# A change to a kernel

A Trainium2 kernel in raw Bass for eight cores. Each change is traced through the code before it is run; then its result is given, and at the end why.

## The inputs

From the reference program:

~~~python
kernel_name = 'mk_adj_preln_d2_adj_r2_b9fc50'
~~~

The reference program's inputs, by name, type and shape, before any split over the cores:

~~~text
x: float32 [8, 1024, 128]
adj: float32 [8, 1024, 1024]
L0_gnn_fc_w: float32 [128, 1024]
L0_gnn_fc_b: float32 [1024]
L0_gnn_q_w: float32 [128, 1]
L0_gnn_q_b: float32 [1]
L0_gnn_k_w: float32 [128, 1]
L0_gnn_k_b: float32 [1]
L0_gnn_fp_w: float32 [1024, 128]
L0_gnn_fp_b: float32 [128]
L1_gnn_w_se: float32 [3, 128]
L1_gnn_b_se: float32 [3]
L1_gnn_conv1_w: float32 [128, 128, 1]
L1_gnn_bn1_g: float32 [128]
L1_gnn_bn1_b: float32 [128]
L1_gnn_bn1_m: float32 [128]
L1_gnn_bn1_v: float32 [128]
L1_gnn_conv2_w: float32 [128, 128, 17]
L1_gnn_bn2_g: float32 [128]
L1_gnn_bn2_b: float32 [128]
L1_gnn_bn2_m: float32 [128]
L1_gnn_bn2_v: float32 [128]
L1_gnn_w_msg: float32 [128, 128]
L1_gnn_b_msg: float32 [128]
L1_gnn_w_ih: float32 [384, 256]
L1_gnn_b_ih: float32 [384]
L1_gnn_w_hh: float32 [384, 128]
L1_gnn_b_hh: float32 [384]
~~~

## The kernel

This version passes the check below. Parts that the changes do not touch are left out, as marked.

~~~python
import math
from contextlib import ExitStack
import numpy as np
import concourse.bass as bass
from concourse import mybir
F32 = mybir.dt.float32
F32R = mybir.dt.float32r
ALU = mybir.AluOpType
ACT = mybir.ActivationFunctionType
AX = mybir.AxisListType
CORES = 8
P = 128
N, D, H, S = 1024, 128, 8, 3
T = N // P
HALF = N // 2
QUARTER = N // 4
W = D + 1
# ... lines 18 to 30 left out
PARTS = ((0, 5), (5, T))
FIRST_PARTS = ((0, T // 2), (T // 2, T))
JOBS = [(0, *part) for part in FIRST_PARTS] + [(h, 0, T) for h in range(1, H - 2)] + [(h, *part) for part in PARTS for h in (H - 2, H - 1)]
JOB_OF_HEAD = [[job[0] for job in JOBS].index(h) for h in range(H)]
JOBS_DONE = (len(JOBS) - 2, len(JOBS))
ROWS_PROD, ROWS_SQ_N, ROWS_SQ_M = (0, 4), (32, 2), (64, 2)
FEATURES = 96
# ... lines 38 to 47 stand in the diff
for _name, _cols in (("kq_w", 2), ("ident", P), ("fcb", H), ("qk_b", 2), ("bn", 8), ("b_gate", 6), ("b_dist", 2),
                     ("dist_scale", 2), ("minus_lo", 2), ("fp_b", D), ("b_msg", D)):
# ... lines 50 to 52 left out
VEC_FIRST = VEC["fp_b"][0]
# ... lines 54 to 59 left out
def build(nc, x, adj_t_in, fc_t_in, fp_in, vecs_in, late_in, raw_in, out, r_dram):
    with ExitStack() as ctx:
        def sb(name, shape, dt=F32):
            return ctx.enter_context(nc.sbuf_tensor(name, shape, dt))
        def sem(name):
            return ctx.enter_context(nc.semaphore(name))
# ... lines 66 to 71 stand in the diff
        tap_sum_hi = sb("tap_sum_hi", [P, ODD_TAPS, D], F32R)
        kern_hi_tiles = sb("kern_hi_tiles", [P, T, N], F32R)
        msg_lo = sb("msg_lo", [P, T, D], F32R)
        msg_hi = sb("msg_hi", [P, T, D], F32R)
        h0_t = sb("h0_t", [P, N])
        x_conv_hi = sb("x_conv_hi", [P, N], F32R)
        with nc.sbuf_tensor("y", [P, T, D], F32) as y:
            pass
        pair_hi, pair_lo = sb("pair_hi", [P, PLANE], F32R), sb("pair_lo", [P, PLANE], F32R)
        with nc.sbuf_tensor("values0", [P, T, W], F32) as values0, nc.sbuf_tensor("values1", [P, T, W], F32) as values1:
            pass
        values = [values0, values1]
        h1_hi, h1_lo = sb("h1_hi", [P, T * W], F32R), sb("h1_lo", [P, T * W], F32R)
        with nc.sbuf_tensor("values2", [P, T, W], F32) as values2:
# ... lines 86 to 88 left out
        with nc.sbuf_tensor("r_row0", [P, N], F32) as r_row0:
            pass
        feat = sb("feat", [P, P, T], F32R)
        with nc.sbuf_tensor("r_row1", [P, N], F32) as r_row1:
            pass
# ... lines 94 to 100 stand in the diff
        p_col = sb("p_col", [P, T, H])
        v_col = sb("v_col", [P, T, H])
# ... lines 103 to 108 left out
        w_kq, w_val = w_all[:, 0:KQ], w_all[:, KQ:].rearrange("p (h d) -> p h d", h=2)
        kq_sum_rep = sb("kq_sum_rep", [P, P])
# ... lines 111 to 117 stand in the diff
        ones = sb("ones", [P, P])
        minus_half = sb("minus_half", [P, T])
# ... lines 120 to 122 left out
        with nc.sbuf_tensor("fc_t", [P, H, D], F32) as fc_t, nc.sbuf_tensor("fp", [P, H, D], F32) as fp:
# ... lines 124 to 129 left out
        w_ih_lo = sb("w_ih_lo", [P, 2, 3 * D], F32R)
        conv_hi = sb("conv_hi", [P, 2, PLANE], F32R)
        conv_lo = sb("conv_lo", [P, 2, PLANE], F32R)
        bn_minus = sb("bn_minus", [P, 1])
        nmp_hi, nmp_lo = dist_l, dist_r
        x_conv_lo = sb("x_conv_lo", [P, N], F32R)
        h0_hi, h0_lo = (buf.rearrange("p e i -> p (e i)")[:, 0:N] for buf in (conv_hi, conv_lo))
        w_val_hi, w_val_lo = x_conv_hi[:, 0:(H - 2) * D], x_conv_lo[:, 0:(H - 2) * D]
        layer1 = sb("layer1", [P, 3, N])
        x1 = layer1[:, 0, :].rearrange("p (t d) -> p t d", t=T)
        h1 = layer1[:, 1, :].rearrange("p (t d) -> p t d", t=T)
        h1_t = layer1[:, 2, :]
        raw = layer1[:, :, :].rearrange("p k n -> p (k n)")[:, 0:RAW_COLS]
        taps_raw, ih_raw = raw[:, 0:TAPS * D], raw[:, TAPS * D:RAW_COLS]
        kern = [ring[:, m, :] for m in range(T)]
        msg_dist = ring[:, 12:14, :].rearrange("p k n -> p (k n)")[:, 0:T * MSG_COLS].rearrange("p (t c) -> p t c", t=T)
        msg, coords = msg_dist[:, :, 0:D], msg_dist[:, :, D:MSG_COLS].rearrange("p t c -> p c t")
        sums_at = ring[:, 13, N - (S + 1) * T:N]
        squares, sq = sums_at[:, 0:S * T].rearrange("p (c t) -> p c t", c=S), sums_at[:, S * T:(S + 1) * T]
        tap_sum = h0_t.rearrange("p (k o) -> p k o", o=D)
        taps = taps_raw.rearrange("p (k o) -> p k o", o=D)
        feat_l, feat_r = feat[:, 0:4 * S + 4, :], feat[:, SIDE:SIDE + 4 * S + 4, :]
        kern_hi = [kern_hi_tiles[:, m, :] for m in range(T)]
# ... lines 153 to 159 stand in the diff
        step, kept = ring[:, 0, :], ring[:, 1, :]
        out_t = ring[:, 2, :]
# ... lines 162 to 171 left out
        def vec(name):
            return vecs[:, VEC[name][0]:VEC[name][1]]
        ident, bn = vec("ident"), vec("bn").rearrange("p (l v) -> p l v", l=2)
        b_gate_in = vec("b_gate").rearrange("p (s g) -> p s g", s=2)
        b_dist, dist_scale, minus_lo = vec("b_dist"), vec("dist_scale"), vec("minus_lo")
        w_msg, conv1_w, w_dist, w_hh = (late[:, a:b] for a, b in (LATE["w_msg"], LATE["conv1"], LATE["w_dist"],
                                                                 LATE["w_hh"]))
        banks = ctx.enter_context(nc.psum_tensor("banks", [P, 8, HALF], F32))
# ... lines 180 to 182 left out
        slot_b = bank_pair(6)
        r0_ps = [banks[:, 2, :], banks[:, 5, :]]
        w_kq_ps, bias_ps = banks[:, 5, :].rearrange("p (h c) -> p h c", h=H), banks[:, 4, 0:H]
        w_first_ps = banks[:, 0, 0:2 * D]
        kt_ps, km_ps = banks[0:H, 0, 2 * P:3 * P], banks[:, 0, 3 * P:3 * P + H]
# ... lines 188 to 193 stand in the diff
        msg_banks = [banks[:, b, 0:3 * MSG_COLS].rearrange("p (k c) -> p k c", k=3) for b in (6, 7, 2)]
        sums_ps = [banks[:, b, :].rearrange("p (e i) -> p e i", e=2) for b in (3, 6)]
        odd_ps = [banks[:, b, 0:WIDE] for b in (0, 7)]
        dist_ps = [bank_pair(1), bank_pair(4)]
# ... lines 198 to 205 stand in the diff
            return o_ps[j % 2][:, i // 3, (i % 3) * W:(i % 3 + 1) * W]
        x_loaded = [sem(f"x_loaded{i}") for i in range(2)]
        vecs_loaded = [sem(f"vecs_loaded{i}") for i in range(2)]
# ... lines 209 to 212 left out
        kq_sum_rep_ready, fp_acc_ready = sem("kq_sum_rep_ready"), sem("fp_acc_ready")
        ln_shift_ready = sem("ln_shift_ready")
        w_product, bout_product = sem("w_product"), sem("bout_product")
# ... lines 216 to 234 left out
        tile_filled, tile_used = sem("tile_filled"), sem("tile_used")
        rden_ready, head_added, y_ready = sem("rden_ready"), sem("head_added"), sem("y_ready")
        x_half_ready, y_tanh_ready, x1_ready = sem("x_half_ready"), sem("y_tanh_ready"), sem("x1_ready")
        h1_turned, h1_t_ready = sem("h1_turned"), sem("h1_t_ready")
        h1_biased_ready = sem("h1_biased_ready")
        x1_blocks_ready, x1_t_loaded = sem("x1_blocks_ready"), sem("x1_t_loaded")
        w_msg_dist_ready, b_diag_ready, b_coord_product = sem("w_msg_dist_ready"), sem("b_diag_ready"), sem("b_coord_product")
        b_msg_dist_ready, feat_clear = sem("b_msg_dist_ready"), sem("feat_clear")
        squares_ready, sq_ready, feat_hi_ready, feat_ready = sem("squares_ready"), sem("sq_ready"), sem("feat_hi_ready"), sem("feat_ready")
        feat_turned, dist_ready = sem("feat_turned"), sem("dist_ready")
        conv1_product, conv_raw_ready = sem("conv1_product"), sem("conv_raw_ready")
        conv_filled, conv_hi_ready, conv_lo_ready = sem("conv_filled"), sem("conv_hi_ready"), sem("conv_lo_ready")
        msg_product, msg_added, msg_ready = sem("msg_product"), sem("msg_added"), sem("msg_ready")
        dist_product, kern_ready, masked_ready = sem("dist_product"), sem("kern_ready"), sem("masked_ready")
        msg_hi_ready, msg_split = sem("msg_hi_ready"), sem("msg_split")
        kern_hi_ready, kern_split = sem("kern_hi_ready"), sem("kern_split")
# ... lines 251 to 256 left out
        h1_hi_ready, h1_split = sem("h1_hi_ready"), sem("h1_split")
        w_hh_hi_ready, w_hh_split = sem("w_hh_hi_ready"), sem("w_hh_split")
        gate_h_product, gate_r_product = sem("gate_h_product"), sem("gate_r_product")
        gate_z_product, gate_n_product = sem("gate_z_product"), sem("gate_n_product")
        gh_ready, r_ready, rgh_ready = sem("gh_ready"), sem("r_ready"), sem("rgh_ready")
# ... lines 262 to 268 stand in the diff
            return buf[:, i * HALF:(i + 1) * HALF]
        def tile_slot(j, t):
            return (T * j + t) % RING
        def token_columns(part):
            return slice(PARTS[part][0] * P, PARTS[part][1] * P)
        def pieces(part):
            a, b = PARTS[part][0] * P, PARTS[part][1] * P
# ... lines 276 to 282 stand in the diff
            return T * 2 * (h // 2) + T * (t // (T // 2)) + 2 * (t % (T // 2)) + h % 2 + 1
        blk = ctx.enter_context(nc.Block())
        def load_x(eng, part):
            span = slice(*LN_PARTS[0][part])
            eng.dma_start(x_in[:, span, :], x[:, span, :]).then_inc(x_loaded[part], 16)
        @blk.sync
        def _(sp):
            load_x(sp, 0)
            sp.dma_start(vecs[:, 0:VEC_FIRST], vecs_in[:, 0:VEC_FIRST]).then_inc(vecs_loaded[0], 16)
            for i in range(2):
                sp.dma_start(half(fc_t.rearrange("p h i -> p (h i)"), i), half(fc_t_in, i)).then_inc(fc_loaded[i], 16)
            sp.dma_start(fp.rearrange("p h d -> p (h d)"), fp_in).then_inc(fp_loaded, 16)
            sp.dma_start(vecs[:, VEC_FIRST:], vecs_in[:, VEC_FIRST:]).then_inc(vecs_loaded[1], 16)
            for i in range(T // 2):
                sp.dma_start(adj_t[:, 2 * i:2 * i + 2, :], adj_t_in[:, 2 * i:2 * i + 2, :]).then_inc(adj_loaded[i], 16)
            sp.wait_ge(r_stored, 16)
            for h in range(1, H):
                if h >= R_ROWS:
                    sp.wait_ge(tile_filled, T * JOB_OF_HEAD[h - R_ROWS + 1])
                sp.dma_start(r_row[h % R_ROWS][:, :], r_dram[h:h + 1, :].to_broadcast([P, N]))\
                  .then_inc(r_loaded[h % R_ROWS], 16)
# ... lines 304 to 316 stand in the diff
            for i in range(len(gate_z_pieces)):
                sp.wait_ge(out_stored[i], 16)
        @blk.gpsimd
        def _(pool):
            pool.memset(ones[:, :], 1.0).then_inc(consts_ready, 1)
            pool.memset(minus_half[:, :], -0.5).then_inc(consts_ready, 1)
            def rstd(layer, part):
                s, span = ln[layer], slice(*LN_PARTS[layer][part])
                pool.wait_ge(s["s_mv"], part + 1)
                pool.tensor_scalar(s["var"][:, span], s["mv"][:, span, 1], EPS, None, ALU.add).then_inc(s["s_var"], 1)
# ... lines 327 to 332 left out
            pool.wait_ge(vecs_loaded[0], 16)
            pool.tensor_scalar(bn_tmp[:, :, 0], bn[:, :, 3], EPS, None, ALU.add).then_inc(bn_step, 1)
# ... lines 335 to 338 left out
            pool.tensor_copy(w_msg_dist[:, D:MSG_COLS], w_dist[:, 0:S]).then_inc(w_msg_dist_ready, 1)
# ... lines 340 to 348 left out
        def _(pe):
# ... lines 350 to 382 left out
            def pair_values(k):
# ... lines 384 to 386 left out
                cols = slice(k // 2 * 2 * D, (k // 2 + 1) * 2 * D)
# ... lines 388 to 421 left out
            pe.transpose(kt_ps, k_part[:, :], ident).then_inc(k_part_turned, 1)
            other_value_weights(6, H)
            pe.wait_ge(k_diag_ready, 1)
            pe.matmul(km_ps, ones[0:H, :], k_diag[:, :], start=True, stop=True).then_inc(k_max_spread, 1)
# ... lines 426 to 431 left out
            def turn_query_rows():
                pe.wait_ge(r_col_ready, 1)
                pe.wait_ge(values_ready, T)
# ... lines 435 to 447 stand in the diff
                    pe.wait_ge(values_ready, T * H)
                a, b = PARTS[part]
                for t in range(a, b):
                    last = pe.transpose(block(h1_turn_ps[part], t - a), h1[:, t, :], ident)
                last.then_inc(h1_turned, 1)
            def attend(j, side):
                h, first, end = JOBS[j]
# ... lines 455 to 458 left out
                for t in range(T):
# ... lines 460 to 467 left out
                    last.then_inc(tile_used, 1)
# ... lines 469 to 482 left out
            def messages(part):
                pe.wait_ge(h1_t_ready, part + 1)
                for a, b, g in MSG_GROUPS[part]:
                    for t in range(a, b):
                        last = pe.matmul(msg_banks[g][:, t - a, :], block(h1_t, t), w_msg_dist[:, :], start=True, stop=True)
                    last.then_inc(msg_product, 1)
            def first_conv(part):
                if part == 1:
                    pe.wait_ge(conv_hi_ready, 1)
                project(conv1_ps, conv1_w, part, P, conv1_product)
            def turn_features(part):
                pe.wait_ge(feat_clear, 3)
                pe.wait_ge(feat_ready, part + 1)
                a, b = PARTS[part]
                for t in range(a, b):
                    last = pe.transpose(block(turned_ps[part], t - a), feat.bitcast(F32)[:, :, t], ident)
                last.then_inc(feat_turned, 1)
            def convolve(i, side):
                at, odd_at = i * QUARTER, (-1, QUARTER - 2)[i]
                even, mixed, odd = sums_ps[i][:, 0, :], sums_ps[i][:, 1, :], odd_ps[i]
                def product(n, ps, w, v, first=False):
                    for work in side.get(n, ()):
                        work()
                    return pe.matmul(ps, w, v, start=first, stop=False, skip_group_check=True)
                n = 0
                for j in range(EVEN_TAPS):
                    for w in (conv2_hi, conv2_lo):
                        product(n, even, w[:, 2 * j, :], conv_hi[:, 0, at + j:at + j + QUARTER], n == 0)
                        n += 1
                for j in range(1, ODD_TAPS + 1):
                    for w in (conv2_hi, conv2_lo):
                        product(n, odd, w[:, 2 * j - 1, :], conv_hi[:, 1, odd_at + j:odd_at + j + WIDE], n == 2 * EVEN_TAPS)
                        n += 1
                pe.wait_ge(conv_lo_ready, i + 1)
                for j in range(EVEN_TAPS):
                    product(n, even, conv2_hi[:, 2 * j, :], conv_lo[:, 0, at + j:at + j + QUARTER])
                    n += 1
                for j in range(1, ODD_TAPS + 1):
                    product(n, odd, conv2_hi[:, 2 * j - 1, :], conv_lo[:, 1, odd_at + j:odd_at + j + WIDE])
                    n += 1
                pe.wait_ge(pads_ready, 2)
                pe.wait_ge(tap_sum_split, 1)
                pe.wait_ge(pair_hi_ready, i + 1)
                for j in range(EVEN_TAPS):
                    for hi in (True, False):
                        w = (conv2_hi if hi else conv2_lo)[:, 0, :] if j == 0 else (tap_sum_hi if hi else tap_sum_lo)[:, j - 1, :]
                        product(n, mixed, w, pair_hi[:, at + j:at + j + QUARTER])
                        n += 1
                pe.wait_ge(pair_split, i + 1)
                for j in range(EVEN_TAPS):
                    w = conv2_hi[:, 0, :] if j == 0 else tap_sum_hi[:, j - 1, :]
                    last = product(n, mixed, w, pair_lo[:, at + j:at + j + QUARTER])
                    n += 1
                last.then_inc(conv2_product, 1)
            def distances(m):
                if m == 0:
                    pe.wait_ge(dist_ready, 4)
                elif m == 1:
                    pe.wait_ge(conv_hi_ready, 2)
                else:
                    pe.wait_ge(kern_ready, m - 1)
                for i in range(2):
                    last = pe.matmul(half(dist_ps[m % 2], i), block(dist_l, m), half(dist_r, i), start=True, stop=True)
                last.then_inc(dist_product, 1)
            def pass_messages(m):
# ... lines 548 to 559 stand in the diff
                                         stop=(m == T - 1 and n == len(terms) - 1), skip_group_check=True)
                if m == T - 1:
# ... lines 562 to 584 left out
            pe.wait_ge(h1_t_ready, 1)
            pe.wait_ge(head_added, JOBS_DONE[0])
            first_conv(0)
            messages(0)
            pe.wait_ge(conv_filled, 1)
# ... lines 590 to 606 stand in the diff
            gate(gate_n_ps, from_in(2, 0), from_in(2, 1), gate_n_product, by_halves=True)
            for i, (cols, slot) in enumerate(gate_z_pieces):
                if i == 2:
                    pe.wait_ge(gh_ready, 1)
                terms = hidden(1) + from_in(1, 0) + from_in(1, 1)
# ... lines 612 to 615 left out
        def _(act):
            def copy(dst, src):
                return act.activation(dst, src, ACT.Copy)
# ... lines 619 to 626 left out
            copy(w_kq.rearrange("p (i h) -> p h i", i=2), w_kq_ps[:, :, 0:2]).then_inc(w_kq_ready, 1)
            act.wait_ge(h0_turned, 1)
            act.activation(half(h0_t, 0), half(slot_b, 0), ACT.Relu).then_inc(h0_t_ready[0], 1)
            act.wait_ge(w_product, 1)
            copy(w_val[:, 0:2, :].rearrange("p h d -> p (h d)"), w_first_ps).then_inc(w_val_ready, 1)
            act.wait_ge(w_product, 2)
            copy(w_rest[:, 0:4 * D], w_rest_ps[0]).then_inc(w_rest_ready, 1)
# ... lines 634 to 672 left out
            copy(h0_hi, h0_t[:, :]).then_inc(h0_hi_ready, 1)
            for k in range(-1, H - 2):
                if k >= 0:
                    scale_pair(k)
                else:
# ... lines 678 to 681 left out
                    copy(w_val_hi, w_rest).then_inc(w_val_hi_ready, 1)
                if k == 2:
                    act.wait_ge(bout_product, 1)
                    copy(b_msg_dist[:, D:MSG_COLS], b_coord_ps).then_inc(b_msg_dist_ready, 1)
                    copy(b_out[:, :], bout_ps).then_inc(b_out_ready, 1)
                    act.wait_ge(raw_loaded, 16)
                    copy(conv2_hi[:, :, :].rearrange("p k o -> p (k o)"), taps_raw).then_inc(split_hi_ready, 1)
                elif k == 3:
                    copy(w_ih_hi[:, :, :].rearrange("p i n -> p (i n)"), ih_raw).then_inc(split_hi_ready, 1)
                    act.wait_ge(late_loaded, 16)
                    copy(w_hh_hi[:, :], w_hh).then_inc(w_hh_hi_ready, 1)
            def tanh_y(part):
                act.wait_ge(head_added, JOBS_DONE[part])
                span = slice(*PARTS[part])
                act.activation(y_tanh[:, span, :], y[:, span, :], ACT.Tanh, scale=0.5).then_inc(y_tanh_ready, 1)
# ... lines 697 to 702 stand in the diff
                                      conv1_ps[:, cols].rearrange("p (i e) -> p e i", e=2), ACT.Relu,
                                      bias=bn_aff[:, 0, 1:2], scale=bn_aff[:, 0, 0:1])
# ... lines 705 to 710 left out
            def split_pairs_hi(part):
                a, b = token_columns(part).start // 2, token_columns(part).stop // 2
                act.wait_ge(pair_ready, part + 1)
                copy(pair_hi[:, EDGE + a:EDGE + b], pair_raw[:, a:b]).then_inc(pair_hi_ready, 1)
            def copy_features(part):
# ... lines 716 to 723 stand in the diff
            copy(tap_sum_hi[:, :, :], tap_sum).then_inc(tap_sum_hi_ready, 1)
            act.wait_ge(tile_filled, T * len(JOBS))
            act.activation(feat[:, :, :], ones[:, None, 0:T].to_broadcast([P, P, T]), ACT.Copy, scale=0.0).then_inc(feat_clear, 1)
            act.wait_ge(feat_clear, 1)
            act.activation(feat_l[:, Q_HI - 2:Q_HI, :], ones[:, None, 0:T].to_broadcast([P, 2, T]), ACT.Copy, scale=-0.5)
            act.activation(feat_r[:, Q_HI:Q_LO + 1, :], ones[:, None, 0:T].to_broadcast([P, 2, T]), ACT.Copy, scale=-0.5)\
# ... lines 730 to 735 stand in the diff
            conv_input_raw(0)
            for buf in (pair_hi, pair_lo):
                for at in (0, PLANE - EDGE):
                    last = act.activation(buf[:, at:at + EDGE], ones[:, 0:EDGE], ACT.Copy, scale=0.0)
# ... lines 740 to 755 stand in the diff
            def conv_hi_part(i):
                act.wait_ge(conv2_added, i + 1)
# ... lines 758 to 772 stand in the diff
            act.wait_ge(gate_h_product, 1)
            act.activation(gh_half[:, :], gate_h_ps, ACT.Identity, bias=b_gate[:, 2:3], scale=0.5).then_inc(gh_ready, 1)
# ... lines 775 to 782 left out
            for i, (cols, slot) in enumerate(gate_z_pieces):
                act.wait_ge(gate_z_product, i + 1)
                act.activation(z_gate[:, cols], slot, ACT.Tanh, bias=b_gate[:, 1:2], scale=0.5).then_inc(z_tanh_ready, 1)
        @blk.vector
        def _(dve):
# ... lines 788 to 822 left out
            dve.tensor_scalar(b_sum[:, :], bias_ps, qk_b_sum[:, 0:1], None, ALU.add).then_inc(b_sum_ready, 1)
            dve.wait_ge(h0_turned, 2)
            dve.tensor_scalar(half(h0_t, 1), half(slot_b, 1), 0.0, None, ALU.max).then_inc(h0_t_ready[1], 1)
# ... lines 826 to 835 left out
            dve.tensor_scalar(k_diag[:, :], ident[0:H, 0:H], k_max[:, 0:1], None, ALU.mult).then_inc(k_diag_ready, 1)
            dve.wait_ge(k_max_spread, 1)
            dve.wait_ge(b_sum_ready, 1)
            dve.tensor_tensor(q_shift[:, :], km_ps, b_sum[:, :], ALU.add).then_inc(q_shift_ready, 1)
            dve.wait_ge(q_shift_ready, 1)
            dve.tensor_tensor(r_col[:, :, :].rearrange("p h t -> p t h"), kq_sb[:, :, H:KQ],
                              q_shift[:, None, :].to_broadcast([P, T, H]), ALU.add).then_inc(q_shifted, 1)
            dve.wait_ge(q_shifted, 1)
            dve.tensor_scalar(r_col[:, :, :], r_col[:, :, :], 0.0, None, ALU.max).then_inc(q_ready, 1)
            dve.tensor_tensor(k_low[:, :, :], kq_sb[:, :, 0:H], km_ps[:, None, :].to_broadcast([P, T, H]), ALU.subtract)\
               .then_inc(k_low_ready, 1)
# ... lines 847 to 858 stand in the diff
                dve.tensor_tensor(y[:, :, :], y[:, :, :], b_out[:, None, :].to_broadcast([P, T, D]), ALU.add)\
                   .then_inc(y_ready, 1)
            def score_tiles(j):
                h, first, end = JOBS[j]
                cols = slice(first * P, end * P)
# ... lines 864 to 869 left out
                for t in range(T):
                    if j == 0 and t % 2 == 0:
                        dve.wait_ge(adj_loaded[t // 2], 16)
                    if T * j + t >= RING:
                        dve.wait_ge(tile_used, T * j + t + 1 - RING)
                    rows = r0_ps[j] if h == 0 else r_row[h % R_ROWS][:, cols]
                    dve.scalar_tensor_tensor(out=ring[:, tile_slot(j, t), cols], in0=rows,
                                             scalar=p_col[:, t, h:h + 1], in1=adj_t[:, t, cols], op0=ALU.max,
                                             op1=ALU.mult).then_inc(tile_filled, 1)
            def add_head(j):
                h, first, end = JOBS[j]
                blocks = end - first
                dve.wait_ge(tile_used, T * (j + 1))
# ... lines 883 to 899 left out
            def late_biases():
                dve.wait_ge(bn_step, 2)
                dve.tensor_tensor(bn_aff[:, :, 0], bn[:, :, 0], bn_tmp[:, :, 1], ALU.mult).then_inc(bn_step, 1)
                dve.wait_ge(bn_step, 3)
                dve.tensor_tensor(bn_tmp[:, :, 0], bn[:, :, 2], bn_aff[:, :, 0], ALU.mult).then_inc(bn_step, 1)
                dve.tensor_scalar(bn_minus[:, :], bn_aff[:, 1, 0:1], -1.0, None, ALU.mult)
                dve.wait_ge(bn_step, 4)
                dve.tensor_tensor(bn_aff[:, :, 1], bn[:, :, 1], bn_tmp[:, :, 0], ALU.subtract).then_inc(bias_ready, 1)
                dve.tensor_tensor(b_gate[:, 0:2], b_gate_in[:, 0, 0:2], b_gate_in[:, 1, 0:2], ALU.add)
# ... lines 909 to 915 stand in the diff
                dve.wait_ge(split_hi_ready, n + 1)
                dve.tensor_tensor(lo, whole, hi.bitcast(F32), ALU.subtract).then_inc(split_ready, 1)
            def first_output(part):
                span = slice(*PARTS[part])
                dve.wait_ge(y_tanh_ready, part + 1)
                dve.scalar_tensor_tensor(out=x1[:, span, :], in0=y_tanh[:, span, :], scalar=0.5,
                                         in1=x_in[:, span, :], op0=ALU.mult, op1=ALU.add).then_inc(x1_ready, 1)
                dve.wait_ge(x1_ready, part + 1)
                moments(1, x1, part)
            def split_conv_in(part):
                cols = slice(token_columns(part).start // 2, token_columns(part).stop // 2)
# ... lines 927 to 931 left out
                dve.tensor_tensor(conv_lo[:, :, padded], conv_raw[:, :, cols], conv_hi[:, :, padded].bitcast(F32),
                                  ALU.subtract).then_inc(conv_lo_ready, 1)
            def split_pairs_lo(part):
                cols = slice(token_columns(part).start // 2, token_columns(part).stop // 2)
# ... lines 936 to 939 left out
            def sum_taps():
                dve.wait_ge(values_ready, T * H)
                dve.tensor_tensor(tap_sum, taps[:, 2:TAPS:2, :], taps[:, 1:TAPS:2, :], ALU.add).then_inc(tap_sum_ready, 1)
# ... lines 943 to 946 left out
            def messages(part):
                dve.wait_ge(b_msg_dist_ready, 2)
                for a, b, g in MSG_GROUPS[part]:
                    dve.wait_ge(msg_product, g + 1)
                    dve.tensor_tensor(msg_dist[:, a:b, :], msg_banks[g][:, 0:b - a, :],
                                      b_msg_dist[:, None, :].to_broadcast([P, b - a, MSG_COLS]), ALU.add).then_inc(msg_added, 1)
            def features(part):
# ... lines 954 to 978 left out
                dve.tensor_tensor(q_lo, sums, q_hi.bitcast(F32), ALU.subtract).then_inc(feat_ready, 1)
            def rectify_messages():
                dve.wait_ge(msg_added, 3)
                dve.tensor_scalar(msg, msg, 0.0, None, ALU.max).then_inc(msg_ready, 1)
            def mask_kernel(m):
                dve.wait_ge(kern_ready, m + 1)
                dve.tensor_tensor(kern[m], kern[m], adj_t[:, m, :], ALU.mult).then_inc(masked_ready, 1)
            def split_messages():
                dve.wait_ge(msg_hi_ready, 1)
                dve.wait_ge(x1_ready, 2)
                dve.tensor_tensor(msg_lo[:, :, :], msg, msg_hi[:, :, :].bitcast(F32), ALU.subtract).then_inc(msg_split, 1)
# ... lines 990 to 995 stand in the diff
                x_even, x_odd = (half(x_conv, i).rearrange("p (i e) -> p e i", e=2)[:, e, :] for e in range(2))
                part = conv_part
                dve.wait_ge(conv2_product, i + 1)
                if i == 1:
                    dve.wait_ge(conv2_added, 1)
                dve.wait_ge(h1_biased_ready, 1)
                dve.scalar_tensor_tensor(out=part, in0=sums_ps[i], scalar=scale, in1=h1_biased[:, i], op0=ALU.mult,
                                         op1=ALU.add).then_inc(conv_mixed, 1)
                dve.wait_ge(conv_mixed, 2 * i + 1)
                dve.scalar_tensor_tensor(out=part[:, 1, :], in0=sums_ps[i][:, 0, :], scalar=minus, in1=part[:, 1, :],
                                         op0=ALU.mult, op1=ALU.add).then_inc(conv_mixed, 1)
                dve.scalar_tensor_tensor(out=x_even, in0=odd[:, i:i + QUARTER], scalar=scale, in1=part[:, 0, :],
                                         op0=ALU.mult, op1=ALU.add)
                dve.wait_ge(conv_mixed, 2 * i + 2)
                dve.scalar_tensor_tensor(out=x_odd, in0=odd[:, i + 1:i + 1 + QUARTER], scalar=minus, in1=part[:, 1, :],
                                         op0=ALU.mult, op1=ALU.add).then_inc(conv2_added, 1)
            def conv_lo_part(i):
                dve.wait_ge(x_conv_hi_ready, i + 1)
                dve.scalar_tensor_tensor(out=half(x_conv_lo, i), in0=half(x_conv, i), scalar=0.0,
                                         in1=half(x_conv_hi, i).bitcast(F32), op0=ALU.max,
                                         op1=ALU.subtract).then_inc(x_conv_ready, 1)
# ... lines 1017 to 1021 left out
            dve.tensor_tensor(h0_lo, h0_t[:, :], h0_hi.bitcast(F32), ALU.subtract).then_inc(h0_split, 1)
            add_head(0)
            dve.wait_ge(w_val_hi_ready, 1)
            dve.tensor_tensor(w_val_lo, w_rest, w_val_hi.bitcast(F32), ALU.subtract).then_inc(w_val_split, 1)
            for j in range(len(JOBS)):
# ... lines 1027 to 1038 left out
                elif j == JOB_OF_HEAD[2]:
                    dve.tensor_scalar(x_in[:, :, :], x_in[:, :, :], 0.5, None, ALU.add).then_inc(x_half_ready, 1)
# ... lines 1041 to 1047 left out
                elif j == JOB_OF_HEAD[5]:
                    sum_taps()
                    dve.wait_ge(w_hh_hi_ready, 1)
                    dve.tensor_tensor(w_hh_lo[:, :], w_hh, w_hh_hi[:, :].bitcast(F32), ALU.subtract).then_inc(w_hh_split, 1)
# ... lines 1052 to 1089 stand in the diff
                   .then_inc(nmp_ready, 1)
            dve.wait_ge(x1_t_loaded, X1_MOVES)
            dve.tensor_tensor(kept[:, :], h1_t[:, :], x1_t[:, :], ALU.add).then_inc(kept_ready, 1)
            dve.wait_ge(gh_ready, 1)
            for i in range(2):
                dve.wait_ge(r_ready, i + 1)
                dve.scalar_tensor_tensor(out=half(gh_half, i), in0=half(r_gate, i), scalar=1.0, in1=half(gh_half, i),
                                         op0=ALU.add, op1=ALU.mult).then_inc(rgh_ready, 1)
            for i in range(2):
                dve.wait_ge(gate_n_product, i + 1)
                dve.wait_ge(rgh_ready, i + 1)
                dve.tensor_tensor(half(r_gate, i), gate_n_ps[i], half(gh_half, i), ALU.add).then_inc(n_added, 1)
            for i in range(2):
                dve.wait_ge(n_ready, i + 1)
                dve.tensor_tensor(half(step, i), half(h1_t, i), half(r_gate, i), ALU.subtract).then_inc(step_ready, 1)
# ... lines 1105 to 1111 stand in the diff
                dve.scalar_tensor_tensor(out=out_t[:, cols], in0=out_t[:, cols], scalar=0.5, in1=kept[:, cols],
                                         op0=ALU.mult, op1=ALU.add).then_inc(out_ready, 1)
# ... lines 1114 to 1120 left out
def kernel(**inputs):
# ... lines 1122 to 1132 left out
    b_dist = np.zeros((FEATURES, 2), np.float32)
    for side, groups in enumerate(((ROWS_PROD, ROWS_SQ_M), (ROWS_PROD, ROWS_SQ_N))):
# ... lines 1135 to 1143 left out
    for side, groups in enumerate((((S, 3 * S), (64 + S, 64 + 2 * S)), ((2 * S, 4 * S), (32 + S, 32 + 2 * S)))):
# ... lines 1145 to 1150 left out
    vec_parts = dict(
        ident=np.eye(P, dtype=np.float32), k_rep=np.broadcast_to(l0("k_w"), (P, P)),
# ... lines 1153 to 1157 left out
        b_dist=b_dist, dist_scale=dist_scale, minus_lo=minus_lo, fp_b=rows(l0("fp_b")), b_msg=rows(l1("b_msg")))
# ... lines 1159 to 1163 left out
    shared = dict(
        fc_t=np.ascontiguousarray(l0("fc_w").reshape(D, H, D).transpose(2, 1, 0).reshape(P, H * D)),
        fp=np.ascontiguousarray(l0("fp_w").reshape(H, D, D).transpose(1, 0, 2).reshape(P, H * D)),
# ... lines 1167 to 1179 left out
~~~

## The check

Each version is built for the chip and then run in the instruction-level simulator with its race detector on. The run must end, and the outputs must be finite and agree with the reference within bounds. A version can fail by a data race, a semaphore race, a deadlock, NaN or inf, wrong values, a read of memory that it has not written, or a refusal by the build. The simulator fills memory that was never written with NaN and refuses most reads of bytes that still belong to an earlier tile. The race detector takes semaphore waits and drains, with what follows from them, as order. Queue order serves between TensorE's matmuls and transposes, except in the row-tile case below; on another engine it does not order a compute instruction's write after an earlier compute instruction's read, whatever the distance. It also counts as data races, when nothing orders them, two engines on one PSUM bank and 32-partition quadrant, reads included; two matmuls from different row tiles of one tiling mode into one bank and quadrant; and two Pool instructions in which different Q7 cores both read or both write the same 16 partitions, the cores being counted from each operand's start partition. A wait on an engine's compute instruction covers its earlier compute instructions. Most reads of SBUF or PSUM bytes last written under another tensor's name are refused, padding included.

## Change 1, to the kernel above

~~~diff
--- before.py
+++ after.py
@@ -38,10 +38,8 @@
 Q_HI, Q_LO = 4 * S + 2, 4 * S + 3
 SIDE = 32
 BLOCK = 32
-X1_MOVES = 16 * (P // BLOCK) ** 2
+X1_MOVES = 2 * 16 * (P // BLOCK) ** 2
 MSG_COLS = D + S
-FULL_TILES = (6, 7)
-SPLIT_TILES = T - len(FULL_TILES)
 MSG_GROUPS = (((0, 3, 0), (3, 5, 1)), ((5, 8, 2),))
 VEC = {}
 _at = 0
@@ -66,6 +64,9 @@
         with nc.sbuf_tensor("ring", [P, RING, N], F32) as ring, nc.sbuf_tensor("adj_t", [P, T, N], F32) as adj_t, \
                 nc.sbuf_tensor("x_in", [P, T, D], F32) as x_in, nc.sbuf_tensor("h0", [P, T, D], F32) as h0:
             pass
+        with nc.sbuf_tensor("x1_turned", [P, T, N], F32) as x1_turned:
+            pass
+        x1_blocks = x1_turned[:, T - 1, :]
         kern_lo_tiles = sb("kern_lo_tiles", [P, T, N], F32R)
         tap_sum_lo = sb("tap_sum_lo", [P, ODD_TAPS, D], F32R)
         sb("ring_rest", [P, RING - T - 2, N])
@@ -94,7 +95,6 @@
         dist_r = sb("dist_r", [P, N], F32R)
         r_row = [r_row0, r_row1]
         w_msg_dist, b_msg_dist = sb("w_msg_dist", [P, MSG_COLS]), sb("b_msg_dist", [P, MSG_COLS])
-        b_dist_diag = sb("b_dist_diag", [P, S])
         kq_sb = sb("kq_sb", [P, T, 2 * H])
         k_low = sb("k_low", [P, T, H])
         r_col = sb("r_col", [P, H, T])
@@ -111,7 +111,8 @@
         b_sum = sb("b_sum", [P, H])
         qk_b_sum = sb("qk_b_sum", [P, 1])
         q_shift = sb("q_shift", [P, H])
-        fp_acc = sb("fp_acc", [P, D])
+        b_cols = sb("b_cols", [P, MSG_COLS])
+        fp_acc, b_dist_diag = b_cols[:, 0:D], b_cols[:, D:MSG_COLS]
         b_out = sb("b_out", [P, D])
         vecs = sb("vecs", [P, VEC_COLS])
         late = sb("late", [P, LATE_COLS])
@@ -153,7 +154,6 @@
         kern_lo = [kern_lo_tiles[:, m, :] for m in range(T)]
         conv_raw = ring[:, 9, :].rearrange("p (e i) -> p e i", e=2)
         h1_biased, x1_t = ring[:, 10, :].rearrange("p (f e i) -> p f e i", f=2, e=2), ring[:, 11, :]
-        x1_blocks = ring[:, T - 1, :]
         x_conv, pair_raw = ring[:, 14, :], ring[:, 14, HALF:N]
         conv_part = ring[:, 13, QUARTER:QUARTER + HALF].rearrange("p (e i) -> p e i", e=2)
         r_gate, gh_half, z_gate = ring[:, 12, :], ring[:, 13, :], ring[:, 15, :]
@@ -188,6 +188,7 @@
         kqv_ps = banks[:, 3:6, 0:3 * (KQ + D)].rearrange("p b (k c) -> p b k c", k=3)
         rt_ps = banks[0:H * T, 3, 0:P]
         w_rest_ps, bout_ps = [banks[:, 6, :], banks[:, 1, 0:2 * D]], slot_b[:, (H - 2) * D:(H - 1) * D]
+        b_cols_ps = slot_b[:, (H - 2) * D:(H - 2) * D + MSG_COLS]
         b_coord_ps = slot_b[:, (H - 1) * D:(H - 1) * D + S]
         h1_turn_ps = [banks[:, 6:8, :].rearrange("p c n -> p (c n)")[:, 0:5 * P], banks[:, 2, 0:3 * P]]
         conv1_ps, turned_ps = bank_pair(4), [bank_pair(6), banks[:, 1, :]]
@@ -198,8 +199,7 @@
         nmp_ps = [banks[:, 3, :], banks[:, 0, :]]
         gate_h_ps, gate_r_ps = bank_pair(1), bank_pair(4)
         gate_n_ps = [banks[:, 0, :], banks[:, 3, :]]
-        gate_z_pieces = [(slice(0, HALF), banks[:, 6, :]), (slice(HALF, HALF + QUARTER), banks[:, 7, 0:QUARTER]),
-                         (slice(HALF + QUARTER, N), banks[:, 1, 0:QUARTER])]
+        gate_z_pieces = [(slice(i * QUARTER, (i + 1) * QUARTER), banks[:, b, 0:QUARTER]) for i, b in enumerate((6, 7, 1, 2))]
         def first_values(t):
             return kqv_ps[:, t // 3, t % 3, KQ:]
         def o_block(j, i):
@@ -262,7 +262,7 @@
         z_tanh_ready, kept_ready = sem("z_tanh_ready"), sem("kept_ready")
         n_added, n_ready, step_ready = sem("n_added"), sem("n_ready"), sem("step_ready")
         step_scaled, out_ready = sem("step_scaled"), sem("out_ready")
-        out_stored = [sem(f"out_stored{i}") for i in range(3)]
+        out_stored = [sem(f"out_stored{i}") for i in range(4)]
         def block(buf, t):
             return buf[:, t * P:(t + 1) * P]
         def half(buf, i):
@@ -276,7 +276,8 @@
             cuts = [a] + [c for c in (HALF,) if a < c < b] + [b]
             return [slice(c, d) for c, d in zip(cuts, cuts[1:])]
         LN_PARTS = (((0, 4), (4, T)), PARTS)
-        DIST_STEPS = (2, 8, 20, 31, 44, 60, 76)
+        EARLY_DIST_STEPS, DIST_STEPS = (65, 70), (2, 10, 24, 36, 52)
+        DIST_AHEAD = len(EARLY_DIST_STEPS) + len(DIST_STEPS)
         def values_done(h, t):
             if h < 2:
                 return T * h + t + 1
@@ -304,13 +305,16 @@
                 if h == R_ROWS - 1:
                     sp.dma_start(raw, raw_in).then_inc(raw_loaded, 16)
                     sp.dma_start(late[:, :], late_in).then_inc(late_loaded, 16)
-            sp.wait_ge(x1_blocks_ready, 1)
-            for q in range(P // BLOCK):
-                for b in range(P // BLOCK):
-                    src = x1_blocks[q * BLOCK:(q + 1) * BLOCK, :].rearrange("p (t d) -> p t d", t=T)
-                    dst = x1_t[b * BLOCK:(b + 1) * BLOCK, :].rearrange("p (t n) -> p t n", t=T)
-                    sp.dma_start(dst[:, :, q * BLOCK:(q + 1) * BLOCK], src[:, :, b * BLOCK:(b + 1) * BLOCK])\
-                      .then_inc(x1_t_loaded, 16)
+            for part, (first, end) in enumerate(PARTS):
+                sp.wait_ge(x1_blocks_ready, part + 1)
+                if part == 0:
+                    sp.wait_ge(tile_used, T * (len(JOBS) - 1))
+                for q in range(P // BLOCK):
+                    for b in range(P // BLOCK):
+                        src = x1_blocks[q * BLOCK:(q + 1) * BLOCK, :].rearrange("p (t d) -> p t d", t=T)
+                        dst = x1_t[b * BLOCK:(b + 1) * BLOCK, :].rearrange("p (t n) -> p t n", t=T)
+                        sp.dma_start(dst[:, first:end, q * BLOCK:(q + 1) * BLOCK],
+                                     src[:, first:end, b * BLOCK:(b + 1) * BLOCK]).then_inc(x1_t_loaded, 16)
             for i, (cols, _) in enumerate(gate_z_pieces):
                 sp.wait_ge(out_ready, i + 1)
                 sp.dma_start(out[:, cols], out_t[:, cols]).then_inc(out_stored[i], 16)
@@ -435,13 +439,10 @@
                 pe.matmul(rt_ps, r_col[:, :, :].rearrange("p h t -> p (h t)"), ident, start=True, stop=True)\
                   .then_inc(r_turned, 1)
             def output_bias():
-                pe.wait_ge(fp_acc_ready, H)
-                pe.wait_ge(vecs_loaded[1], 16)
+                pe.wait_ge(fp_acc_ready, H + 1)
+                pe.wait_ge(b_diag_ready, 1)
                 pe.wait_ge(values_ready, T * 5)
-                pe.matmul(bout_ps, ones[:, :], fp_acc[:, :], start=True, stop=False)
-                pe.matmul(bout_ps, ident, vec("fp_b"), start=False, stop=True)
-                pe.wait_ge(b_diag_ready, 1)
-                pe.matmul(b_coord_ps, ones[:, :], b_dist_diag[:, :], start=True, stop=True).then_inc(bout_product, 1)
+                pe.matmul(b_cols_ps, ones[:, :], b_cols[:, :], start=True, stop=True).then_inc(bout_product, 1)
             def turn_h1(part):
                 pe.wait_ge(ln[1]["s_out"], part + 1)
                 if part == 0:
@@ -548,12 +549,8 @@
                 if m == 0:
                     pe.wait_ge(msg_split, 1)
                     pe.wait_ge(conv2_added, 1)
-                if m in FULL_TILES:
-                    pe.wait_ge(masked_ready, m + 1)
-                    terms = ((msg, kern),)
-                else:
-                    pe.wait_ge(kern_split, m + 1)
-                    terms = ((msg_hi, kern_hi), (msg_lo, kern_hi), (msg_hi, kern_lo))
+                pe.wait_ge(kern_split, m + 1)
+                terms = ((msg_hi, kern_hi), (msg_lo, kern_hi), (msg_hi, kern_lo))
                 for i in range(2):
                     for n, (sent, tiles) in enumerate(terms):
                         last = pe.matmul(nmp_ps[i], sent[:, m, :], half(tiles[m], i), start=(m == 0 and n == 0),
@@ -590,17 +587,19 @@
             pe.wait_ge(split_ready, 2)
             pe.wait_ge(pads_ready, 1)
             pe.wait_ge(head_added, JOBS_DONE[1])
-            convolve(0, {46: [lambda: turn_h1(1)], 51: [lambda: turn_features(0)], 57: [lambda: messages(1)],
-                         60: [lambda: first_conv(1)], 76: [lambda: turn_features(1)]})
+            side = {40: [lambda: turn_h1(1)], 47: [lambda: messages(1)], 49: [lambda: turn_features(0)],
+                    51: [lambda: first_conv(1)], 54: [lambda: turn_features(1)]}
+            side |= {n: [lambda m=m: distances(m)] for m, n in enumerate(EARLY_DIST_STEPS)}
+            convolve(0, side)
             pe.wait_ge(conv_filled, 2)
-            convolve(1, {n: [lambda m=m: distances(m)] for m, n in enumerate(DIST_STEPS)})
+            convolve(1, {n: [lambda m=m: distances(m)] for m, n in enumerate(DIST_STEPS, len(EARLY_DIST_STEPS))})
             for m in range(T):
                 pass_messages(m)
-                if m < T - len(DIST_STEPS):
-                    distances(m + len(DIST_STEPS))
+                if m < T - DIST_AHEAD:
+                    distances(m + DIST_AHEAD)
             pe.wait_ge(kern_ready, T)
             pe.wait_ge(w_hh_split, 1)
-            pe.wait_ge(h1_split, 1)
+            pe.wait_ge(h1_split, 2)
             gate(halves(gate_h_ps), hidden(2), [], gate_h_product)
             pe.wait_ge(x_conv_ready, 2)
             gate(halves(gate_r_ps), hidden(0) + from_in(0, 0), from_in(0, 1), gate_r_product, by_halves=True)
@@ -697,6 +696,10 @@
             def copy_h1_t(part):
                 act.wait_ge(h1_turned, part + 1)
                 act.activation(h1_t[:, token_columns(part)], h1_turn_ps[part], ACT.Relu).then_inc(h1_t_ready, 1)
+            def split_h1_hi(part):
+                cols = token_columns(part)
+                act.wait_ge(h1_t_ready, part + 1)
+                copy(h1_hi[:, cols], h1_t[:, cols]).then_inc(h1_hi_ready, 1)
             def conv_input(part, buf, at):
                 cols = token_columns(part)
                 return act.activation(buf[:, :, at + cols.start // 2:at + cols.stop // 2],
@@ -716,8 +719,11 @@
                 cols = token_columns(part)
                 act.wait_ge(feat_turned, part + 1)
                 turned = turned_ps[part][:, 0:cols.stop - cols.start]
+                if part == 1:
+                    act.wait_ge(dist_ready, 3)
                 copy(dist_l[:, cols], turned).then_inc(dist_ready, 1)
-                copy(dist_r[0:SIDE, cols], turned[SIDE:2 * SIDE, :]).then_inc(dist_ready, 1)
+                if part == 0:
+                    copy(dist_r[0:SIDE, cols], turned[SIDE:2 * SIDE, :]).then_inc(dist_ready, 1)
             tanh_y(0)
             act.wait_ge(tap_sum_ready, 1)
             act.wait_ge(tile_used, T * (len(JOBS) - 1))
@@ -730,6 +736,7 @@
                .then_inc(feat_clear, 1)
             act.activation(dist_r[:, :], ones[:, None, :].to_broadcast([P, T, P]), ACT.Copy, scale=0.0).then_inc(feat_clear, 1)
             copy_h1_t(0)
+            split_h1_hi(0)
             act.wait_ge(bias_ready, 2)
             conv_input_hi(0)
             tanh_y(1)
@@ -740,16 +747,13 @@
             last.then_inc(pads_ready, 1)
             split_pairs_hi(0)
             copy_h1_t(1)
-            act.wait_ge(h1_t_ready, 2)
+            split_h1_hi(1)
             act.activation(h1_biased[:, :, :, :], h1_t.rearrange("p (f i e) -> p f e i", f=2, e=2), ACT.Identity,
                            bias=bn_aff[:, 1, 1:2]).then_inc(h1_biased_ready, 1)
             copy_features(0)
             conv_input_hi(1)
+            copy_features(1)
             conv_input_raw(1)
-            copy_features(1)
-            split_pairs_hi(1)
-            act.wait_ge(msg_ready, 1)
-            copy(msg_hi[:, :, :], msg).then_inc(msg_hi_ready, 1)
             def split_kernel_hi(m):
                 act.wait_ge(masked_ready, m + 1)
                 copy(kern_hi[m], kern[m]).then_inc(kern_hi_ready, 1)
@@ -758,15 +762,18 @@
                 act.activation(half(x_conv_hi, i), half(x_conv, i), ACT.Relu).then_inc(x_conv_hi_ready, 1)
             for m in range(T):
                 act.wait_ge(dist_product, m + 1)
-                if m == T - 1:
-                    act.wait_ge(x1_t_loaded, X1_MOVES)
                 act.activation(kern[m], dist_ps[m % 2], ACT.Exp, scale=2.0).then_inc(kern_ready, 1)
-                if 0 < m <= SPLIT_TILES:
+                if m == 0:
+                    split_pairs_hi(1)
+                else:
                     split_kernel_hi(m - 1)
-                if m == 3:
+                if m == 2:
+                    act.wait_ge(msg_ready, 1)
+                    copy(msg_hi[:, :, :], msg).then_inc(msg_hi_ready, 1)
+                if m == 4:
                     conv_hi_part(0)
+            split_kernel_hi(T - 1)
             conv_hi_part(1)
-            copy(h1_hi[:, 0:N], h1_t[:, :]).then_inc(h1_hi_ready, 1)
             act.wait_ge(nmp_product, 1)
             for i in range(2):
                 copy(half(nmp_hi, i), nmp_ps[i]).then_inc(nmp_hi_ready, 1)
@@ -847,12 +854,11 @@
             def sum_output_bias():
                 for h in range(H):
                     if h == 0:
-                        dve.tensor_scalar(fp_acc[:, :], fp[:, 0, :], vec("fcb")[:, 0:1], None, ALU.mult)\
-                           .then_inc(fp_acc_ready, 1)
-                        continue
-                    dve.wait_ge(fp_acc_ready, h)
-                    dve.scalar_tensor_tensor(out=fp_acc[:, :], in0=fp[:, h, :], scalar=vec("fcb")[:, h:h + 1],
-                                             in1=fp_acc[:, :], op0=ALU.mult, op1=ALU.add).then_inc(fp_acc_ready, 1)
+                        dve.wait_ge(vecs_loaded[1], 16)
+                        dve.tensor_scalar(fp_acc, vec("fp_b"), 1.0 / P, None, ALU.mult).then_inc(fp_acc_ready, 1)
+                    dve.wait_ge(fp_acc_ready, h + 1)
+                    dve.scalar_tensor_tensor(out=fp_acc, in0=fp[:, h, :], scalar=vec("fcb")[:, h:h + 1], in1=fp_acc,
+                                             op0=ALU.mult, op1=ALU.add).then_inc(fp_acc_ready, 1)
             def add_output_bias():
                 dve.wait_ge(b_out_ready, 1)
                 dve.wait_ge(head_added, JOB_OF_HEAD[5])
@@ -909,7 +915,7 @@
                 dve.tensor_copy(b_gate[:, 2:3], b_gate_in[:, 1, 2:3]).then_inc(bn_step, 1)
                 dve.wait_ge(bn_step, 5)
                 dve.tensor_scalar(b_gate[:, :], b_gate[:, :], 0.5, None, ALU.mult).then_inc(bias_ready, 1)
-                dve.tensor_scalar(b_dist_diag[:, :], ident[:, 0:S], b_dist[:, 1:2], None, ALU.mult).then_inc(b_diag_ready, 1)
+                dve.tensor_scalar(b_dist_diag, ident[:, 0:S], b_dist[:, 1:2], None, ALU.mult).then_inc(b_diag_ready, 1)
                 dve.wait_ge(vecs_loaded[1], 16)
                 dve.tensor_copy(b_msg_dist[:, 0:D], vec("b_msg")).then_inc(b_msg_dist_ready, 1)
             def split_lo(n, lo, whole, hi):
@@ -990,6 +996,18 @@
             def split_kernel_lo(m):
                 dve.wait_ge(kern_hi_ready, m + 1)
                 dve.tensor_tensor(kern_lo[m], kern[m], kern_hi[m].bitcast(F32), ALU.subtract).then_inc(kern_split, 1)
+            def split_h1_lo(part):
+                cols = token_columns(part)
+                dve.wait_ge(h1_hi_ready, part + 1)
+                dve.tensor_tensor(h1_lo[:, cols], h1_t[:, cols], h1_hi[:, cols].bitcast(F32), ALU.subtract).then_inc(h1_split, 1)
+            def turn_x1(part):
+                cols = token_columns(part)
+                dve.wait_ge(x1_ready, part + 1)
+                dve.transpose(x1_blocks[:, cols], layer1[:, 0, cols]).then_inc(x1_blocks_ready, 1)
+            def copy_last_features():
+                cols = token_columns(1)
+                dve.wait_ge(feat_turned, 2)
+                dve.tensor_copy(dist_r[0:SIDE, cols], turned_ps[1][SIDE:2 * SIDE, 0:cols.stop - cols.start]).then_inc(dist_ready, 1)
             def conv_add(i):
                 scale, minus = bn_aff[:, 1, 0:1], bn_minus[:, 0:1]
                 odd = odd_ps[i]
@@ -1052,38 +1070,40 @@
                 elif j == JOBS_DONE[0] - 1:
                     dve.wait_ge(x_half_ready, 1)
                     first_output(0)
+                    turn_x1(0)
                     normalise(1, x1, h1, 0)
                 elif j == JOBS_DONE[0]:
                     split_tap_sums()
+            split_h1_lo(0)
             first_output(1)
             split_conv_in(0)
             messages(0)
             normalise(1, x1, h1, 1)
             split_pairs_lo(0)
             features(0)
-            dve.wait_ge(x1_ready, 2)
-            dve.transpose(x1_blocks, layer1[:, 0, :]).then_inc(x1_blocks_ready, 1)
+            split_h1_lo(1)
             messages(1)
             features(1)
+            rectify_messages()
+            copy_last_features()
+            turn_x1(1)
             split_conv_in(1)
-            rectify_messages()
+            mask_kernel(0)
             split_pairs_lo(1)
-            mask_kernel(0)
-            split_messages()
             mask_kernel(1)
             split_kernel_lo(0)
+            mask_kernel(2)
+            split_kernel_lo(1)
             conv_add(0)
-            for m in range(2, T):
+            split_messages()
+            for m in range(3, T):
                 mask_kernel(m)
-                if m - 1 < SPLIT_TILES:
-                    split_kernel_lo(m - 1)
-                if m == 3:
-                    conv_lo_part(0)
-                if m == 6:
-                    conv_add(1)
+                split_kernel_lo(m - 1)
+            dve.wait_ge(x1_t_loaded, X1_MOVES)
+            split_kernel_lo(T - 1)
+            conv_add(1)
+            conv_lo_part(0)
             conv_lo_part(1)
-            dve.wait_ge(h1_hi_ready, 1)
-            dve.tensor_tensor(h1_lo[:, 0:N], h1_t[:, :], h1_hi[:, 0:N].bitcast(F32), ALU.subtract).then_inc(h1_split, 1)
             for i in range(2):
                 dve.wait_ge(nmp_hi_ready, i + 1)
                 dve.tensor_tensor(half(nmp_lo, i), nmp_ps[i], half(nmp_hi, i).bitcast(F32), ALU.subtract)\
@@ -1105,7 +1125,7 @@
             dve.wait_ge(kept_ready, 1)
             for i, (cols, _) in enumerate(gate_z_pieces):
                 dve.wait_ge(z_tanh_ready, i + 1)
-                dve.wait_ge(step_ready, 1 if i == 0 else 2)
+                dve.wait_ge(step_ready, 1 + i // 2)
                 dve.scalar_tensor_tensor(out=out_t[:, cols], in0=z_gate[:, cols], scalar=1.0, in1=step[:, cols],
                                          op0=ALU.subtract, op1=ALU.mult).then_inc(step_scaled, 1)
                 dve.wait_ge(step_scaled, i + 1)
~~~

### Trace

1. The hunks in order.
- Constants: `X1_MOVES` doubles to 512. `FULL_TILES` and `SPLIT_TILES` go.
- SBUF: `x1_turned` [P,T,N] is opened and closed right after the `ring` group, and `x1_blocks` is its slot 7. `b_cols` merges `fp_acc` and `b_dist_diag`.
- PSUM: `b_cols_ps` covers 131 columns. `gate_z_pieces` becomes four quarters in banks 6, 7, 1, 2, with four `out_stored` semaphores.
- SP: the x1 block moves run in two parts.
- PE: one bias matmul, all kernel tiles split, two distances moved into `convolve(0)`.
- ACT: `split_h1_hi` by part, `copy_features(1)` moved, and the `x1_t_loaded` wait before the last `Exp` removed.
- DVE: bias sum with 9 steps, `split_h1_lo`, `turn_x1`, `copy_last_features`, a reordered tail, and an `x1_t_loaded` wait before `split_kernel_lo(T - 1)`.

2. Move count. There are 4 × 4 blocks, 2 parts and 16 per DMA, which gives 512 = `X1_MOVES`. All increments are needed, so the count agrees.

3. Where is `x1_turned`? `ring` is the first tensor of its group, and the group is released by `pass`. The next allocation starts at the same address, as `kern_lo_tiles` does after it. Slots are 4096 bytes. `kern_lo_tiles` fills slots 0–7, `tap_sum_lo` slot 8 (`tap_sum` reshapes N = 1024 columns into 8 × 128), `ring_rest` the next RING−10 and `tap_sum_hi` one more, which is RING in total. So the overlay starts at ring slot 0, and `x1_turned[:, 7, :]` is the same bytes as `ring[:, 7, :]` and `kern_lo[7]`.

4. Does the early `turn_x1(0)` hit a live attention tile? RING is defined in left-out lines. With 17 slots, which fits the views up to slot 15 plus `tap_sum_hi`, slot 7 holds tiles 7, 24, 41, 58 and 75. Tile 58 is job 7. Tile 75 is job 9, whose columns are 640:1024. The part 0 transpose writes 0:640 after `head_added` 9, which follows `tile_used` 72. Disjoint columns settle that place. Part 1 writes 640:1024 after `x1_ready` 2, past `head_added` 11.

5. Destination `x1_t` is ring slot 11. Under the same count its last tile is 79, and SP waits `tile_used` 80 before the part 0 moves. That covers both tile 79 and tile 62.

6. Who overwrites slot 7 after the moves read it? `kern = [ring[:, m, :] for m in range(T)]` is unchanged, so `kern[7]` is ring slot 7. ACT runs `act.activation(kern[m], dist_ps[m % 2], ACT.Exp, scale=2.0)` with m = 7. Before the change, `if m == T - 1: act.wait_ge(x1_t_loaded, X1_MOVES)` stood in front of it. That wait is removed.

7. Does another wait replace it? At m = 7 ACT has waited `dist_product` 8. `distances(7)` is issued after `pass_messages(0)` and waits `kern_ready` 6. `pass_messages(0)` waits `msg_split` 1, `conv2_added` 1 and `kern_split` 1. All of these come from DVE, ahead of its new `dve.wait_ge(x1_t_loaded, X1_MOVES)`. ACT's own earlier waits in the loop are `masked_ready` up to 6, `pair_ready` 2, `msg_ready` 1 and `conv2_added` 1. None of them comes from a DMA completion of the moves.

8. Could the new DVE wait cover it? DVE's loop `for m in range(3, T)` ends with `mask_kernel(7)`, which waits `kern_ready` 8, so the `Exp` has already written slot 7 and the mask rewrites it. Only afterwards comes the `x1_t_loaded` wait. It orders the write of `kern_lo[7]`, which is the third write to those bytes.

9. Does SP issue order help? SP issues 32 DMAs after `x1_blocks_ready` 1 and 2. The Trainium skill's DMA page says the ordering a kernel author has is the completion semaphore, reached at the full increment. Nothing ties the issue of part 1's last move, let alone its read, to ACT's m = 7. The DMA read of `x1_blocks` and ACT's write of `kern[7]` are therefore unordered.

10. Bias path. `b_cols_ps` spans `slot_b` 768:899, that is bank 7 columns 256:387, inside one bank. `bout_ps` is 768:896 and `b_coord_ps` 896:899, so the readers match. The sum of `fp_b / 128` over 128 partitions of ones restores `fp_b`. Increments of `fp_acc_ready` are 1 + 8 = 9 = H + 1. DVE waits `vecs_loaded[1]` first. Arithmetic and waits agree.

11. `dist_ready`: ACT part 0 gives 2, DVE's `copy_last_features` gives 1, then ACT waits 3 and gives the fourth. No other set of three exists. Bank 1 is thereby read by DVE and then ACT, never together. DVE's write of `dist_r` follows `feat_turned` 2, which follows `feat_clear` 3.

12. Early distances. Step 65 uses banks 1 and 2 after `dist_ready` 4, which covers `turned_ps[1]` and DVE's earlier `messages(1)`. Step 70 uses banks 4 and 5 after `conv_hi_ready` 2. Which instruction increments that semaphore is left out, so the question of `conv_input_raw(1)` stays open. Both wait for work issued at steps 40–54, so no cycle appears.

13. `h1_hi` lies on `values0`. The ACT part 0 copy comes after `tile_used` 80, which covers job 9. The mapping of heads to value buffers is left out. `split_h1_lo` stands after DVE's loop.

14. Tail order. DVE's `split_kernel_lo(1)` needs `kern_hi_ready` 2, given at ACT's m = 2 before `msg_hi`. `conv_add(0)` precedes ACT's m = 4 wait for it. The gate pieces 2 and 3 in banks 1 and 2 follow `gh_ready`. `step_ready` 1 + i//2 gives 1, 1, 2, 2. No cycle is visible.

15. Weighing. The unordered pair of steps 6–9 exists on every schedule: the x1 moves read slot 7 while ACT's last `Exp`, and then DVE's mask, may write it. Wrong values or a refused read by name would need particular timing, and no earlier certain fault was found. The forecast is a data race in SBUF.

Verdict before the run: it fails with a data race (chance of passing: 10 in 100).

### Result

The version failed with a data race.

~~~text
RaceCondition: Single-core race (core 0)
WRITE(ring) without proper synchronization with prior op READ(x1_turned) that updates x1_t_loaded to 16, but this WRITE only waited on x1_t_loaded >= 0. The prior op is SDMA packets on HWDGE queue of SP (qSPDynamicHW) engines 0,1,2,3,4,5,6,7,8,9,10,11,12,13,14,15 (#19 on engine 0).
Prior Instruction I-80 :  SP DMACopy wait:S[tile_used]>=80 out=[dt.float32@ring_set+11264:[[16384, 32], [128, 5], [1, 32]]] in=[dt.float32@x1_turned_set+7168:[[8192, 32], [128, 5], [1, 32]]] queue=qSPDynamicHW mode=Copy oob_is_err=True cce_op=AluOpType.bypass single_packet=False ant_dge_precooked=False  update:S[x1_t_loaded]+=16
Current Instruction I-1627 : ACT Activation wait:S[dist_product]>=8 out=[dt.float32@ring_set+7168:[[16384, 128], [1, 1024]]] in=[dt.float32@banks_set+2048:[[4096, 128], [1, 1024]], 0, 2, 0] func=ActivationFunctionType.Exp  update:S[kern_ready]++1
~~~

## Trying a fix

Steps 6 to 9 found it: the prior READ(x1_turned) at +7168 is an SP x1 move, and ACT's WRITE(ring) at +7168 is the last `Exp`. ACT waited `x1_t_loaded` >= 0. The wait for `X1_MOVES` must stand before that write; DVE's comes too late.

~~~diff
--- before.py
+++ after.py
@@ -763,4 +763,6 @@
             for m in range(T):
                 act.wait_ge(dist_product, m + 1)
+                if m == T - 1:
+                    act.wait_ge(x1_t_loaded, X1_MOVES)
                 act.activation(kern[m], dist_ps[m % 2], ACT.Exp, scale=2.0).then_inc(kern_ready, 1)
                 if m == 0:
~~~

All 32 moves add 512, the full `X1_MOVES`, so every read of slot 7 precedes the `Exp`; DVE's mask and `kern_lo[7]` follow through `kern_ready` 8. Both `turn_x1` calls stand before DVE's `mask_kernel(0)`, so ACT's wait closes no cycle. What remains is a second fault in the tail after this `Exp`, such as the four gate quarters or `h1_lo`; their printed waits look complete. Chance of passing: 87 in 100.

The patched version passed the check.

The pass confirms that the wait before the last `Exp` closes the reported race and that no second fault hid behind it in the simulator; the patched version was not run on a chip. The patch cures the fault, and gives up the overlap of that `Exp` with the moves. DVE's wait before `split_kernel_lo(T - 1)` is now redundant, as it follows `kern_ready` 8. Placing `x1_blocks` on bytes with a later next writer is another place to mend.

## Why change 1 failed

The rule rests on what the Trainium skill's DMA page gives: the order that an author has after a DMA is its completion semaphore at the full count. An engine's write over bytes that a DMA reads is in order when it comes after a wait for that count, on the same engine or on one whose later signal the engine has waited for. Before the change ACT's own wait on `x1_t_loaded` supplied it. A late move on a chip could copy kernel values into `x1_t`; how often was not measured.

The trace in hindsight. Steps 6 to 9 decided it.

Step 4 is false: "With 17 slots". The message's ring row is 16384 elements, so 16 slots. Slot 7 holds tiles 7, 23, 39, 55, 71 and 87, not "7, 24, 41, 58 and 75". Tile 71 is job 8, covered by `tile_used` 72; tile 87 is job 10, columns 640:1024, so its conclusion holds.

Step 5 is false: "its last tile is 79". Slot 11 ends with 59 and 75, both covered by `tile_used` 80.

Both guessed RING from left-out lines. Steps 12 and 13 left `conv_hi_ready` and the value-buffer mapping open; the failing run stops at this race, but the patched version keeps those lines and passes.

To carry over. When a buffer that DMAs read overlays memory with several later writers, list the writers in program order and check that a wait for the full DMA count is ordered before the first one, on its own engine or through another engine's signal. Here the first one is `Exp` rather than `split_kernel_lo`.
